# A change to a kernel

A Trainium2 kernel in Tile for eight cores. Each change is traced through the code before it is run; then its result is given, and at the end why.

## The inputs

From the reference program:

~~~python
kernel_name = 'mk_prb_d1_jaxref_r8_12c2d6'
~~~

The reference program's inputs, by name, type and shape, before any split over the cores:

~~~text
L0_attn_hidden_states: bfloat16 [4, 512, 512]
L0_attn_Wq: bfloat16 [4096, 512]
L0_attn_Wk: bfloat16 [1024, 512]
L0_attn_Wv: bfloat16 [1024, 512]
L0_attn_Wo: bfloat16 [512, 4096]
L0_attn_Wg: bfloat16 [4096, 512]
L0_attn_Win: bfloat16 [32, 512]
L0_attn_dt_bias: bfloat16 [32]
L0_attn_A_log_bias: bfloat16 [32]
L0_attn_gnorm_w: bfloat16 [128]
L0_ffn_router_w: bfloat16 [512, 16]
L0_ffn_router_b: bfloat16 [16]
L0_ffn_router_bias: bfloat16 [16]
L0_ffn_ew1: bfloat16 [16, 512, 128]
L0_ffn_eb1: bfloat16 [16, 128]
L0_ffn_ew2: bfloat16 [16, 512, 128]
L0_ffn_eb2: bfloat16 [16, 128]
L0_ffn_ew3: bfloat16 [16, 128, 512]
L0_ffn_eb3: bfloat16 [16, 512]
L0_ffn_sw1: bfloat16 [512, 256]
L0_ffn_sb1: bfloat16 [256]
L0_ffn_sw2: bfloat16 [512, 256]
L0_ffn_sb2: bfloat16 [256]
L0_ffn_sw3: bfloat16 [256, 512]
L0_ffn_sb3: bfloat16 [512]
~~~

## The kernel

This version passes the check below.

~~~python
import ml_dtypes
import numpy as np
import concourse.bass as bass
from concourse import mybir
from concourse.libnrt import PhysicalAddress
from concourse.replica_groups import get_dma_mask_from_physical, logical_to_physical_core_id
BF = mybir.dt.bfloat16
F32 = mybir.dt.float32
ALU = mybir.AluOpType
ACT = mybir.ActivationFunctionType
AX = mybir.AxisListType
GROUP = [list(range(8))]
def input_shard_spec():
    seq = ("core_a", "core_b")
    a = "L0_attn_"
    f = "L0_ffn_"
    return {
        a + "hidden_states": (seq, None, None),
        a + "Wq": ("hbm", None),
        a + "Wk": ("hbm", None),
        a + "Wv": ("hbm", None),
        a + "Wg": ("hbm", None),
        a + "Win": ("hbm", None),
        a + "dt_bias": ("hbm",),
        a + "A_log_bias": ("hbm",),
        a + "Wo": (None, "hbm"),
        f + "ew1": ("hbm", None, None),
        f + "ew2": ("hbm", None, None),
        f + "ew3": ("hbm", None, None),
        f + "eb1": ("hbm", None),
        f + "eb2": ("hbm", None),
        f + "eb3": ("hbm", None),
        f + "sw1": (None, "hbm"),
        f + "sw2": (None, "hbm"),
        f + "sb1": ("hbm",),
        f + "sb2": ("hbm",),
        f + "sw3": ("hbm", None),
    }
def _tables():
    inv = 1.0 / 10000.0 ** (np.arange(0, 128, 2, dtype=np.float32) / 128)
    ang = np.arange(512, dtype=np.float32)[None, :] * inv[:, None]
    cos = np.concatenate([np.cos(ang), np.cos(ang)], 0)
    sin = np.concatenate([np.sin(ang), -np.sin(ang)], 0)
    ident = np.eye(128, dtype=np.float32)
    ones = np.ones((128, 128), np.float32)
    mask = np.where(np.arange(128)[None, :] >= np.arange(128)[:, None], 0.0, -1e30).astype(np.float32)
    hot = np.zeros((128, 16, 16), np.float32)
    for h in range(16):
        hot[:, h, h] = 1.0 / 128
    sel = np.zeros((128, 16, 128), np.float32)
    for h in range(16):
        for r in (h, 32 + h, 64 + h):
            sel[r, h, :] = 1.0
    ca = np.concatenate([ident, ones, mask, hot.reshape(128, -1)], 1)
    cb = np.concatenate([cos, sin], 1)
    return [t.astype(ml_dtypes.bfloat16) for t in (ca, cb, sel.reshape(128, -1))] + [ident]
def kernel(tc, ins, outs):
    nc = tc.nc
    out = outs[0]
    I = {k.replace("L0_attn_", "").replace("L0_ffn_", ""): v for k, v in ins.items()}
    ca_np, cb_np, sel_np, id_np = _tables()
    ca_d = nc.inline_tensor(ca_np, name="ca_tab")
    cb_d = nc.inline_tensor(cb_np, name="cb_tab")
    sel_d = nc.inline_tensor(sel_np, name="sel_tab")
    id_d = nc.inline_tensor(id_np, name="id_tab")
    pid = nc.sync.partition_id()
    half = pid % 2
    NOSYNC = mybir.DependencyInfo(mybir.DependencyClass.NoSync, mybir.DependencyReason.DATA)
    sp_last = [None]
    def sp(ins_):
        if sp_last[0] is not None:
            tc.add_manual_dep(ins_.ins, sp_last[0].ins.name, NOSYNC, reason="sp order")
        sp_last[0] = ins_
        return ins_
    phase = {"ln": [], "silu": [], "ln2": []}
    def act(ph, *a, **k):
        ins_ = nc.scalar.activation(*a, **k)
        if ph == "silu":
            prev = phase["ln"] if not phase["silu"] else phase["silu"][:1]
        elif ph == "ln2":
            prev = phase["silu"] if not phase["ln2"] else phase["ln2"][:1]
        else:
            prev = phase["ln"][:1]
        for p in prev:
            tc.add_manual_dep(ins_.ins, p.ins.name, NOSYNC, reason="act table order")
        phase[ph].append(ins_)
        return ins_
    with (
        tc.tile_pool(name="const", bufs=1) as cp,
        tc.tile_pool(name="ov", bufs=1) as ov,
        tc.tile_pool(name="work", bufs=2) as wp,
        tc.tile_pool(name="psmm", bufs=3, space=bass.MemoryType.PSUM) as pmm,
        tc.tile_pool(name="pssc", bufs=2, space=bass.MemoryType.PSUM) as psc,
        tc.tile_pool(name="psy", bufs=2, space=bass.MemoryType.PSUM) as psy,
        tc.tile_pool(name="pso", bufs=1, space=bass.MemoryType.PSUM) as pso,
    ):
        def mm_tile(dt=F32, shape=(128, 512)):
            return pmm.tile(list(shape), dt, tag="mm", name="mm")
        x = cp.tile([128, 4, 512], BF, name="x")
        xv = I["hidden_states"][0].rearrange("(t p) d -> p t d", p=128)
        nc.scalar.dma_start(out=x[:, 0:2], in_=xv[:, 0:2])
        nc.gpsimd.dma_start(out=x[:, 2:4], in_=xv[:, 2:4])
        eps = cp.tile([128, 1], F32, name="eps")
        nc.vector.memset(eps[:], 1e-5)
        warm = cp.tile([128, 512], BF, name="warm")
        nc.vector.memset(warm[:], 0.0)
        wps = pso.tile([128, 512], F32, tag="o", name="wps")
        for i in range(16):
            nc.tensor.matmul(wps[:], warm[:, 0:128], warm[:], start=True, stop=True)
        ca = cp.tile([128, 640], BF, name="ca")
        nc.scalar.dma_start(out=ca[:], in_=ca_d[:, :])
        ld0 = nc.scalar.preload_act_table_set("natural_log_exp_and_others")
        phase["ln"].append(ld0)
        ident, ones, mask = (ca[:, 128 * i:128 * i + 128] for i in range(3))
        hot = ca[:, 384:640].rearrange("p (h m) -> p h m", h=16)
        WinT = cp.tile([128, 4, 16], BF, name="WinT")
        sp(nc.sync.dma_start_transpose(out=WinT[:], in_=I["Win"][:, :]))
        WkT = ov.tile([128, 4, 512], BF, name="WkT", offset=40960)
        sp(nc.sync.dma_start_transpose(out=WkT[:], in_=I["Wk"][:, :]))
        cb = cp.tile([128, 1024], BF, name="cb")
        nc.gpsimd.dma_start(out=cb[:], in_=cb_d[:, :])
        cosT, sinS = cb[:, 0:512], cb[:, 512:1024]
        idf = cp.tile([128, 128], F32, name="idf")
        nc.gpsimd.dma_start(out=idf[:], in_=id_d[:, :])
        dtb = cp.tile([16, 2], BF, name="dtb")
        nc.gpsimd.dma_start(out=dtb[:, 0:1], in_=I["dt_bias"][:].unsqueeze(1))
        nc.gpsimd.dma_start(out=dtb[:, 1:2], in_=I["A_log_bias"][:].unsqueeze(1))
        sel = cp.tile([128, 2048], BF, name="sel")
        nc.gpsimd.dma_start(out=sel[:], in_=sel_d[:, :])
        sel3 = sel[:].rearrange("p (h j) -> p h j", h=16)
        rw = cp.tile([128, 4, 16], BF, name="rw")
        nc.gpsimd.dma_start(out=rw[:], in_=I["router_w"][:, :].rearrange("(k p) e -> p k e", p=128))
        rb = cp.tile([128, 2, 16], BF, name="rb")
        nc.gpsimd.dma_start(out=rb[:, 0, :], in_=I["router_b"][:].partition_broadcast(128))
        nc.gpsimd.dma_start(out=rb[:, 1, :], in_=I["router_bias"][:].partition_broadcast(128))
        xT = ov.tile([128, 4, 512], BF, name="xT", offset=36864)
        sp(nc.sync.dma_start_transpose(out=xT[:], in_=I["hidden_states"][0]))
        WvT = ov.tile([128, 4, 512], BF, name="WvT", offset=45056)
        sp(nc.sync.dma_start_transpose(out=WvT[:], in_=I["Wv"][:, :]))
        WqT = []
        WgT = []
        WoT = []
        def load_t(lst, name, g, pool, src, **k):
            t = pool.tile([128, 4, 512], BF, name=f"{name}{g}", **k)
            sp(nc.sync.dma_start_transpose(out=t[:], in_=src))
            lst.append(t)
        for g in range(4):
            load_t(WqT, "WqT", g, ov, I["Wq"][g * 512:(g + 1) * 512, :], offset=g * 4096)
        w1 = ov.tile([128, 9, 4, 128], BF, name="w1", offset=61440)
        w2 = ov.tile([128, 9, 4, 128], BF, name="w2", offset=70656)
        w3 = cp.tile([128, 9, 512], BF, name="w3")
        for t, s in ((w1, "sw1"), (w2, "sw2")):
            sp(nc.sync.dma_start(out=t[:, 8], in_=I[s][:, :].rearrange("(k p) i -> p k i", p=128)))
        sp(nc.sync.dma_start(out=w3[:, 8], in_=I["sw3"][:, :]))
        for t, e in ((w1, "ew1"),):
            sp(nc.sync.dma_start(out=t[:, 0:8].rearrange("p e k i -> p (e k) i"),
                                 in_=I[e][:, :, :].rearrange("e (k p) i -> p (e k) i", p=128)))
        for t, e in ((w2, "ew2"),):
            sp(nc.sync.dma_start(out=t[:, 0:8].rearrange("p e k i -> p (e k) i"),
                                 in_=I[e][:, :, :].rearrange("e (k p) i -> p (e k) i", p=128)))
        sp(nc.sync.dma_start(out=w3[:, 0:8], in_=I["ew3"][:, :, :].rearrange("e i d -> i e d")))
        brow = cp.tile([19, 128], BF, name="brow")
        nc.gpsimd.dma_start(out=brow[0:8, :], in_=I["eb1"][:, :])
        nc.gpsimd.dma_start(out=brow[8:9, :], in_=I["sb1"][:].unsqueeze(0))
        nc.gpsimd.dma_start(out=brow[9:17, :], in_=I["eb2"][:, :])
        nc.gpsimd.dma_start(out=brow[17:18, :], in_=I["sb2"][:].unsqueeze(0))
        nc.gpsimd.dma_start(out=brow[18:19, :], in_=I["gnorm_w"][:].unsqueeze(0))
        eb3a = cp.tile([9, 512], BF, name="eb3a")
        nc.gpsimd.dma_start(out=eb3a[0:8, :], in_=I["eb3"][:, :])
        nc.gpsimd.dma_start(out=eb3a[8:9, :], in_=I["sb3"][:].unsqueeze(0))
        G3 = cp.tile([96, 512], BF, name="G3")
        nc.vector.memset(G3[:], 0.0)
        gl = cp.tile([9, 512], BF, name="gl")
        nc.vector.memset(gl[:], 0.5)
        st = cp.tile([128, 4, 6], F32, name="st")
        mv = cp.tile([128, 4, 2], F32, name="mv")
        rs = cp.tile([128, 4], F32, name="rs")
        nm = cp.tile([128, 4], F32, name="nm")
        nmr = cp.tile([128, 4], F32, name="nmr")
        xn = ov.tile([128, 4, 512], BF, name="xn", offset=32768)
        xnT = cp.tile([128, 4, 512], BF, name="xnT")
        for t in range(4):
            nc.vector.bn_stats(out=st[:, t], in_=x[:, t])
            nc.vector.bn_aggr(out=mv[:, t], in_=st[:, t])
            if t % 2 == 1:
                ts = slice(t - 1, t + 1)
                act("ln", rs[:, ts], mv[:, ts, 1], ACT.Ln, bias=eps[:, 0:1])
                act("ln", rs[:, ts], rs[:, ts], ACT.Exp, scale=-0.5)
                nc.vector.tensor_scalar(out=nm[:, ts], in0=mv[:, ts, 0], scalar1=-1.0, scalar2=None, op0=ALU.mult)
                nc.vector.tensor_tensor(out=nmr[:, ts], in0=nm[:, ts], in1=rs[:, ts], op=ALU.mult)
                for tt in (t - 1, t):
                    nc.vector.tensor_scalar(out=xn[:, tt], in0=x[:, tt], scalar1=rs[:, tt:tt + 1], scalar2=nmr[:, tt:tt + 1], op0=ALU.mult, op1=ALU.add)
                for tt in (t - 1, t):
                    tp = mm_tile(BF, (128, 4, 128))
                    for k in range(4):
                        nc.tensor.transpose(tp[:, k], xn[:, tt, k * 128:(k + 1) * 128], ident)
                    nc.vector.tensor_copy(out=xnT[:, :, tt * 128:(tt + 1) * 128], in_=tp[:])
        def proj(ps, lhs, rhs):
            for k in range(4):
                nc.tensor.matmul(ps, lhs(k), rhs(k), start=(k == 0), stop=(k == 3))
        zp = psy.tile([16, 512], F32, tag="y", name="zp")
        proj(zp[:], lambda k: WinT[:, k, :], lambda k: xnT[:, k, :])
        z = ov.tile([16, 512], F32, name="z", offset=49152)
        dtbf = cp.tile([16, 2], F32, name="dtbf")
        nc.vector.tensor_copy(out=dtbf[:], in_=dtb[:])
        nA = cp.tile([16, 1], F32, name="nA")
        act("ln", nA[:], dtbf[:, 1:2], ACT.Exp)
        nc.vector.tensor_scalar(out=z[:], in0=zp[:], scalar1=dtbf[:, 0:1], scalar2=None, op0=ALU.add)
        za = ov.tile([16, 512], F32, name="za", offset=51200)
        nc.vector.scalar_tensor_tensor(out=za[:], in0=z[:], scalar=-1.0, in1=z[:], op0=ALU.mult, op1=ALU.min)
        act("ln", za[:], za[:], ACT.Exp)
        act("ln", za[:], za[:], ACT.Ln, bias=1.0)
        dt = ov.tile([16, 512], F32, name="dt", offset=53248)
        nc.vector.scalar_tensor_tensor(out=dt[:], in0=z[:], scalar=0.0, in1=za[:], op0=ALU.max, op1=ALU.add)
        gg = z
        nc.vector.tensor_scalar(out=gg[:], in0=dt[:], scalar1=nA[:, 0:1], scalar2=-1.0, op0=ALU.mult, op1=ALU.mult)
        rst = ov.tile([16, 4, 128], F32, name="rst", offset=55296)
        nc.vector.memset(rst[:], 1.0)
        nc.vector.memset(rst[:, :, 0:1], 0.0)
        G = ov.tile([16, 512], F32, name="G", offset=57344)
        nc.vector.tensor_tensor_scan(out=G[:], data0=rst[:].rearrange("p a b -> p (a b)"), data1=gg[:], initial=0.0, op0=ALU.mult, op1=ALU.add)
        ld = za
        nc.vector.tensor_scalar(out=ld[:], in0=dt[:], scalar1=1e-30, scalar2=None, op0=ALU.max)
        act("ln", ld[:], ld[:], ACT.Ln)
        nc.vector.tensor_tensor(out=ld[:], in0=ld[:], in1=G[:], op=ALU.subtract)
        ldp = psy.tile([128, 4, 16], F32, tag="y", name="ldp")
        for c in range(4):
            nc.tensor.transpose(ldp[:, c], ld[:, c * 128:(c + 1) * 128], idf[0:16, 0:16])
        nG = cp.tile([128, 4, 16], F32, name="nG")
        nc.vector.tensor_copy(out=nG[:], in_=ldp[:])
        Gr = ov.tile([16, 512], F32, name="Gr", offset=59392)
        nc.vector.tensor_copy(out=G3[0:16, :], in_=G[:])
        nc.vector.tensor_tensor(out=Gr[:], in0=G[:], in1=G3[0:16, :], op=ALU.subtract)
        nc.vector.tensor_copy(out=G3[32:48, :], in_=Gr[:])
        Gm = cp.tile([16, 512], BF, name="Gm")
        nc.vector.tensor_copy(out=Gm[:], in_=Gr[:])
        nc.vector.tensor_tensor(out=Gr[:], in0=Gr[:], in1=Gm[:], op=ALU.subtract)
        nc.vector.tensor_copy(out=G3[64:80, :], in_=Gr[:])
        eg16 = cp.tile([16, 512], BF, name="eg16")
        act("ln", eg16[:], G[:], ACT.Exp)
        egd = nc.dram_tensor("eg_dram", [16, 512], BF)
        sp(nc.sync.dma_start(out=egd[:, :], in_=eg16[:]))
        eG = ov.tile([128, 16, 384], BF, name="eG", offset=32768)
        def rope(ps, dst, adder):
            nc.scalar.activation(dst, ps[:], ACT.Copy)
            t1 = wp.tile([128, 512], BF, name="t1", tag="t1")
            nc.vector.tensor_tensor(out=t1[:], in0=dst, in1=cosT, op=ALU.mult)
            t2 = wp.tile([128, 512], BF, name="t2", tag="t2")
            nc.vector.tensor_tensor(out=t2[0:64], in0=dst[64:128], in1=sinS[64:128], op=ALU.mult)
            nc.vector.tensor_tensor(out=t2[64:128], in0=dst[0:64], in1=sinS[0:64], op=ALU.mult)
            adder.tensor_tensor(out=dst, in0=t1[:], in1=t2[:], op=ALU.add)
        kT = cp.tile([128, 4, 512], BF, name="kT")
        ktok = cp.tile([128, 4, 3, 128], BF, name="ktok")
        vt = cp.tile([128, 4, 512], BF, name="vt")
        for g in range(4):
            ps = mm_tile()
            proj(ps[:], lambda k: WkT[:, k, g * 128:(g + 1) * 128], lambda k: xnT[:, k, :])
            rope(ps, kT[:, g, :], nc.vector)
        for t in range(4):
            ps = mm_tile()
            proj(ps[:], lambda k: xnT[:, k, t * 128:(t + 1) * 128], lambda k: WvT[:, k, :])
            nc.scalar.activation(vt[:, t], ps[:], ACT.Copy)
        lg = psy.tile([128, 4, 16], F32, tag="y", name="lg")
        for t in range(4):
            proj(lg[:, t], lambda k: xT[:, k, t * 128:(t + 1) * 128], lambda k: rw[:, k, :])
        csp = psy.tile([128, 16], F32, tag="y", name="csp")
        proj(csp[:], lambda k: ones, lambda k: rw[:, k, :])
        cs = cp.tile([128, 16], F32, name="cs")
        nc.vector.tensor_copy(out=cs[:], in_=csp[:])
        L = cp.tile([128, 4, 16], F32, name="L")
        rbf = cp.tile([128, 2, 16], F32, name="rbf")
        nc.vector.tensor_copy(out=rbf[:], in_=rb[:])
        for t in range(4):
            nc.vector.scalar_tensor_tensor(out=L[:, t], in0=cs[:], scalar=nm[:, t:t + 1], in1=lg[:, t], op0=ALU.mult, op1=ALU.add)
            nc.vector.scalar_tensor_tensor(out=L[:, t], in0=L[:, t], scalar=rs[:, t:t + 1], in1=rbf[:, 0], op0=ALU.mult, op1=ALU.add)
        r4 = cp.tile([128, 4], F32, name="r4")
        nc.vector.tensor_reduce(out=r4[:], in_=L[:], axis=AX.X, op=ALU.max)
        bc4 = lambda t: t.unsqueeze(2).to_broadcast([128, 4, 16])
        nc.vector.tensor_tensor(out=L[:], in0=L[:], in1=bc4(r4[:]), op=ALU.subtract)
        act("ln", L[:], L[:], ACT.Exp)
        nc.vector.tensor_reduce(out=r4[:], in_=L[:], axis=AX.X, op=ALU.add)
        nc.vector.reciprocal(out=r4[:], in_=r4[:])
        S = cp.tile([128, 4, 16], F32, name="S")
        nc.vector.tensor_tensor(out=S[:], in0=L[:], in1=bc4(r4[:]), op=ALU.mult)
        nc.vector.tensor_tensor(out=S[:], in0=S[:], in1=rbf[:, 1].unsqueeze(1).to_broadcast([128, 4, 16]), op=ALU.add)
        gm = cp.tile([128, 4, 4], F32, name="gm")
        nc.vector.tensor_reduce(out=gm[:], in_=S[:].rearrange("p t (g e) -> p (t g) e", g=4), axis=AX.X, op=ALU.max)
        mx = cp.tile([128, 4, 2], F32, name="mx")
        mn = cp.tile([128, 4, 2], F32, name="mn")
        nc.vector.tensor_tensor(out=mx[:], in0=gm[:, :, 0:2], in1=gm[:, :, 2:4], op=ALU.max)
        nc.vector.tensor_tensor(out=mn[:], in0=gm[:, :, 0:2], in1=gm[:, :, 2:4], op=ALU.min)
        th = cp.tile([128, 4, 2], F32, name="th")
        nc.vector.tensor_tensor(out=th[:, :, 0], in0=mx[:, :, 0], in1=mx[:, :, 1], op=ALU.min)
        nc.vector.tensor_tensor(out=th[:, :, 1], in0=mn[:, :, 0], in1=mn[:, :, 1], op=ALU.max)
        nc.vector.tensor_tensor(out=th[:, :, 0], in0=th[:, :, 0], in1=th[:, :, 1], op=ALU.max)
        kp = cp.tile([128, 4, 4], F32, name="kp")
        nc.vector.tensor_tensor(out=kp[:], in0=gm[:], in1=th[:, :, 0:1].to_broadcast([128, 4, 4]), op=ALU.is_lt)
        nc.vector.tensor_scalar(out=kp[:], in0=kp[:], scalar1=-1e30, scalar2=None, op0=ALU.mult)
        Sm = cp.tile([128, 4, 16], F32, name="Sm")
        nc.vector.tensor_tensor(out=Sm[:].rearrange("p t (g e) -> p (t g) e", g=4), in0=S[:].rearrange("p t (g e) -> p (t g) e", g=4),
                                in1=kp[:].rearrange("p t g -> p (t g)").unsqueeze(2).to_broadcast([128, 16, 4]), op=ALU.add)
        m8 = cp.tile([128, 4, 8], F32, name="m8")
        for t in range(4):
            nc.vector.max(out=m8[:, t], in_=Sm[:, t])
        nc.vector.tensor_tensor(out=Sm[:], in0=Sm[:], in1=m8[:, :, 1:2].to_broadcast([128, 4, 16]), op=ALU.is_ge)
        nc.vector.tensor_tensor(out=S[:], in0=S[:], in1=Sm[:], op=ALU.mult)
        gp = psy.tile([16, 512], F32, tag="y", name="gp")
        for t in range(4):
            nc.tensor.transpose(gp[:, t * 128:(t + 1) * 128], S[:, t], idf[:])
        gT = cp.tile([16, 512], BF, name="gT")
        nc.vector.tensor_copy(out=gT[:], in_=gp[:])
        gd = nc.dram_tensor("gate_dram", [16, 512], BF)
        sp(nc.sync.dma_start(out=gd[:, :], in_=gT[:]))
        sp(nc.sync.dma_start(out=gl[0:8, :], in_=gd[bass.ds(half * 8, 8), :]))
        gb = ov.tile([128, 8, 512], BF, name="gb", offset=45056)
        sp(nc.sync.dma_start(out=gb[:], in_=gd[bass.ds(half * 8, 8), :].partition_broadcast(128)))
        sp(nc.sync.dma_start(out=eG[:], in_=egd[:, 128:512].partition_broadcast(128)))
        for g in range(4):
            load_t(WgT, "WgT", g, ov, I["Wg"][g * 512:(g + 1) * 512, :], offset=16384 + g * 4096)
        for g in range(4):
            load_t(WoT, "WoT", g, cp, I["Wo"][:, g * 512:(g + 1) * 512])
        Pd = cp.tile([128, 4, 16, 128], BF, name="Pd")
        q = cp.tile([128, 16, 512], BF, name="q")
        def q_head(h):
            g = h // 4
            ps = mm_tile()
            proj(ps[:], lambda k: WqT[g][:, k, (h % 4) * 128:(h % 4 + 1) * 128], lambda k: xnT[:, k, :])
            rope(ps, q[:, h, :], nc.gpsimd)
            gbp = psc.tile([128, 512], F32, tag="sc", name="gbp")
            nc.tensor.matmul(gbp[:], sel3[0:96, h, :], G3[:], start=True, stop=False)
            nc.tensor.matmul(gbp[:].rearrange("p (c i) -> p c i", c=4), ident, mask.unsqueeze(1).to_broadcast([128, 4, 128]), start=False, stop=True)
            for c in range(4):
                act("ln", Pd[:, c, h, :], gbp[:, c * 128:(c + 1) * 128], ACT.Exp, bias=nG[:, c, h:h + 1])
        for h in range(4):
            q_head(h)
        bp = psy.tile([128, 19], BF, tag="y", name="bp")
        nc.tensor.transpose(bp[:], brow[:], ident[0:19, 0:19])
        bc = cp.tile([128, 19], F32, name="bc")
        nc.vector.tensor_copy(out=bc[:], in_=bp[:])
        gnc = bc[:, 18:19]
        for h in range(4, 16):
            q_head(h)
            if h % 4 == 0 or h == 15:
                for g in (3 if h == 15 else h // 4 - 1,):
                    tp = mm_tile(BF, (128, 3, 128))
                    for c in range(3):
                        nc.tensor.transpose(tp[:, c], kT[:, g, c * 128:(c + 1) * 128], ident)
                    nc.vector.tensor_copy(out=ktok[:, g], in_=tp[:])
        acc = [psc.tile([128, 512], F32, tag="sc", name="acc"), psc.tile([128, 512], F32, tag="sc", name="acc"),
               psy.tile([128, 512], F32, tag="y", name="acc"), psy.tile([128, 512], F32, tag="y", name="acc")]
        us = {}
        def hidden(e):
            u = wp.tile([128, 512], BF, name="u", tag="u")
            p1 = mm_tile()
            proj(p1[:], lambda k: w1[:, e, k, :], lambda k: xnT[:, k, :])
            s1 = wp.tile([128, 512], BF, name="s1", tag="s1")
            act("silu", s1[:], p1[:], ACT.Silu, bias=bc[:, e:e + 1])
            if e < 8:
                nc.vector.tensor_tensor(out=s1[:], in0=s1[:], in1=gb[:, e], op=ALU.mult)
            p2 = mm_tile()
            proj(p2[:], lambda k: w2[:, e, k, :], lambda k: xnT[:, k, :])
            nc.vector.scalar_tensor_tensor(out=u[:], in0=p2[:], scalar=bc[:, 9 + e:10 + e], in1=s1[:], op0=ALU.add, op1=ALU.mult)
            us[e] = u
        def down(e, last):
            for c in range(4):
                nc.tensor.matmul(acc[c][:], us[e][:, c * 128:(c + 1) * 128], w3[:, e, :], start=(e == 8), stop=last)
        ld1 = nc.scalar.preload_act_table_set("silu_and_others")
        for p in phase["ln"]:
            tc.add_manual_dep(ld1.ins, p.ins.name, NOSYNC, reason="act table order")
        phase["silu"].append(ld1)
        hidden(8)
        prev = 8
        for e in range(8):
            hidden(e)
            down(prev, False)
            prev = e
        for c in range(4):
            nc.tensor.matmul(acc[c][:], gl[:, c * 128:(c + 1) * 128], eb3a[:], start=False, stop=False)
        down(prev, True)
        base = [ov.tile([128, 512], F32, name=f"base{c}", offset=45056 + 2048 * c) for c in range(4)]
        for c in range(4):
            nc.vector.scalar_tensor_tensor(out=base[c][:], in0=x[:, c], scalar=0.5, in1=acc[c][:], op0=ALU.mult, op1=ALU.add)
        sg = ov.tile([128, 16, 512], BF, name="sg", offset=0)
        yg = sg
        St = ov.tile([128, 4, 2, 512], BF, name="St", offset=53248)
        def gate(h):
            ps = mm_tile()
            proj(ps[:], lambda k: WgT[h // 4][:, k, (h % 4) * 128:(h % 4 + 1) * 128], lambda k: xnT[:, k, :])
            act("silu", sg[:, h, :], ps[:], ACT.Silu)
        def attn(g, c):
            cl = slice(c * 128, (c + 1) * 128)
            hs = slice(4 * g, 4 * g + 4)
            sc = psc.tile([128, 4, 128], F32, tag="sc", name="sc")
            nc.tensor.matmul(sc[:], kT[:, g, cl], q[:, hs, cl], start=True, stop=True)
            Pm = wp.tile([128, 4, 128], BF, name="Pm", tag="Pm")
            nc.vector.tensor_tensor(out=Pm[:], in0=sc[:], in1=Pd[:, c, hs, :], op=ALU.mult)
            if c < 3:
                xw = wp.tile([128, 4, 128], BF, name="xw", tag="xw")
                nc.gpsimd.tensor_tensor(out=xw[:], in0=vt[:, c, g * 128:(g + 1) * 128].unsqueeze(1).to_broadcast([128, 4, 128]),
                                        in1=Pd[:, c, hs, 127:128].to_broadcast([128, 4, 128]), op=ALU.mult)
                cps = mm_tile()
                nc.tensor.matmul(cps[:], ktok[:, g, c, :], xw[:].rearrange("p h e -> p (h e)"), start=True, stop=True)
                new, old = St[:, g, c % 2], St[:, g, (c + 1) % 2]
                if c == 0:
                    nc.scalar.activation(new, cps[:], ACT.Copy)
                else:
                    sd = wp.tile([128, 4, 128], BF, name="sd", tag="sd")
                    nc.gpsimd.tensor_tensor(out=sd[:], in0=old.rearrange("p (h e) -> p h e", h=4),
                                            in1=eG[:, hs, c * 128 - 1:c * 128].to_broadcast([128, 4, 128]), op=ALU.mult)
                    nc.vector.tensor_tensor(out=new, in0=cps[:], in1=sd[:].rearrange("p h e -> p (h e)"), op=ALU.add)
            yp = psy.tile([128, 4, 128], F32, tag="y", name="yp")
            nc.tensor.matmul(yp[:], vt[:, c, g * 128:(g + 1) * 128], Pm[:], start=True, stop=(c == 0))
            if c > 0:
                old = St[:, g, (c + 1) % 2]
                qd = wp.tile([128, 4, 128], BF, name="qd", tag="qd")
                nc.vector.tensor_tensor(out=qd[:], in0=q[:, hs, cl], in1=eG[:, hs, c * 128 - 128:c * 128], op=ALU.mult)
                for j in range(4):
                    nc.tensor.matmul(yp[:, j], old[:, j * 128:(j + 1) * 128], qd[:, j, :], start=False, stop=(j == 3))
            nc.scalar.activation(q[:, hs, cl], yp[:], ACT.Square)
            ysb = wp.tile([128, 4, 128], BF, name="ysb", tag="ysb")
            nc.scalar.activation(ysb[:], yp[:], ACT.Copy)
            nc.vector.tensor_tensor(out=sg[:, hs, cl], in0=ysb[:], in1=sg[:, hs, cl], op=ALU.mult)
        every = [ov.tile([128, 8, 512], BF, name=f"every{c}", offset=(16384, 24576, 61440, 69632)[c]) for c in range(4)]
        part = [cp.tile([128, 512], BF, name=f"part{c}") for c in range(4)]
        lnr = cp.tile([16, 512], F32, name="lnr")
        rstd = cp.tile([16, 512], BF, name="rstd")
        def norm(c):
            cl = slice(c * 128, (c + 1) * 128)
            ssp = pso.tile([16, 128], F32, tag="o", name="ssp")
            for h in range(16):
                nc.tensor.matmul(ssp[:], hot[:, h, :], q[:, h, cl], start=(h == 0), stop=(h == 15))
            act("ln2", lnr[:, cl], ssp[:], ACT.Ln, bias=eps[0:16, 0:1])
            act("ln2", rstd[:, cl], lnr[:, cl], ACT.Exp, scale=-0.5)
        def scale(c):
            cl = slice(c * 128, (c + 1) * 128)
            for g in range(4):
                hs = slice(4 * g, 4 * g + 4)
                rbp = mm_tile(F32, (128, 4, 128))
                for j in range(4):
                    nc.tensor.matmul(rbp[:, j], sel3[0:16, 4 * g + j, :], rstd[:, cl], start=True, stop=True)
                nc.vector.scalar_tensor_tensor(out=yg[:, hs, cl], in0=rbp[:], scalar=gnc, in1=sg[:, hs, cl], op0=ALU.mult, op1=ALU.mult)
        def project(c):
            cl = slice(c * 128, (c + 1) * 128)
            op = psc.tile([128, 512], F32, tag="sc", name="op")
            for h in range(16):
                nc.tensor.matmul(op[:], yg[:, h, cl], WoT[h // 4][:, h % 4, :], start=(h == 0), stop=(h == 15))
            nc.vector.tensor_tensor(out=part[c][:], in0=op[:], in1=base[c][:], op=ALU.add)
        def exchange(c):
            cl = slice(c * 128, (c + 1) * 128)
            for arm in tc.SwitchCoreId([mybir.EngineType.Pool], n=128):
                me = arm.logical
                r = me % 8
                phys = [logical_to_physical_core_id(me - r + t) for t in (r, 0)]
                dst = PhysicalAddress.from_phys(phys[1])
                cc.remote_dma(every[c][:, r, :], part[c][:], remote_sem=cc.sems[c], pid=dst.pnc, routing_id=dst.rid,
                              dma_engine_mask=get_dma_mask_from_physical(*phys))
                if r == 0:
                    total = sum(
                        get_dma_mask_from_physical(logical_to_physical_core_id(me + t), phys[0]).bit_count() for t in range(8))
                    cc.wait_inc(cc.sems[c], total, acquire=[every[c][:]])
            ev = every[c][:].rearrange("p (s t) f -> p s t f", t=2)
            nc.vector.tensor_tensor(out=ev[:, :, 0], in0=ev[:, :, 0], in1=ev[:, :, 1], op=ALU.add)
            nc.sync.dma_start(out=out[:, cl, :].rearrange("s p d -> p s d"), in_=ev[:, :, 0])
        for h in range(4):
            gate(h)
        for g in range(3):
            for c in range(4):
                attn(g, c)
                gate(4 * g + 4 + c)
        ld2 = nc.scalar.preload_act_table_set("natural_log_exp_and_others")
        for p in phase["silu"]:
            tc.add_manual_dep(ld2.ins, p.ins.name, NOSYNC, reason="act table order")
        phase["ln2"].append(ld2)
        for c in range(4):
            attn(3, c)
            norm(c)
        for c in range(4):
            nc.gpsimd.memset(every[c][:], 0.0)
        with tc.collective(replica_groups=GROUP, shared_outs=[t[:] for t in every], sems=4) as cc:
            scale(0)
            for c in range(4):
                if c < 3:
                    scale(c + 1)
                project(c)
                exchange(c)
~~~

## The check

Each version is built for the chip and then run in the instruction-level simulator with its race detector on. The run must end, and the outputs must be finite and agree with the reference within bounds. A version can fail by a data race, a semaphore race, a deadlock, NaN or inf, wrong values, a read of memory that it has not written, or a refusal by the build. The simulator fills memory that was never written with NaN and refuses most reads of bytes that still belong to an earlier tile. Tile gives a tile its slot at its first write; tiles of one tag take their slots in the order in which the code first writes them, while other ready work may be reordered; a deadlock over slots is found when the kernel is built.

## Change 1, to the kernel above

~~~diff
--- before.py
+++ after.py
@@ -474,8 +474,6 @@
         for c in range(4):
             attn(3, c)
             norm(c)
-        for c in range(4):
-            nc.gpsimd.memset(every[c][:], 0.0)
         with tc.collective(replica_groups=GROUP, shared_outs=[t[:] for t in every], sems=4) as cc:
             scale(0)
             for c in range(4):
~~~

### Trace

1. The diff has one hunk. It removes the loop `for c in range(4): nc.gpsimd.memset(every[c][:], 0.0)` that stood after the last `attn(3, c)`/`norm(c)` pair and before `with tc.collective(...)`. It touches the four tiles `every[0..3]`, bf16 [128, 8, 512], in pool `ov`. No semaphore, tag, shape or PSUM bank changes.

2. Bytes of the tiles. Each is 8·512·2 = 8192 bytes per partition. `every[0]` is 16384..24576, `every[1]` 24576..32768, `every[2]` 61440..69632, `every[3]` 69632..77824. Earlier owners are WgT0 and WgT1 (4096 each from 16384) under `every[0]`, and WgT2 and WgT3 under `every[1]`. `w1` (9·4·128·2 = 9216 bytes, 61440..70656) lies under `every[2]` and the start of `every[3]`, and `w2` (70656..79872) under the rest of `every[3]`. Space does not change.

3. Remaining writers of `every[c]`. With the memset gone, the text holds `cc.remote_dma(every[c][:, r, :], part[c][:], ...)`, then the in-place `nc.vector.tensor_tensor(out=ev[:, :, 0], in0=ev[:, :, 0], in1=ev[:, :, 1], ...)`. The second is itself a reader, so it cannot supply its own inputs.

4. Where does the remote write land? `phys = [logical_to_physical_core_id(me - r + t) for t in (r, 0)]` gives the sender `me` and the target `me - r`. For me = 0: r = 0, target 0, slot 0. For me = 3: r = 3, target 0, slot 3. For me = 7: r = 7, target 0, slot 7. All eight slots are filled on core 0, and no DMA names core 1 to 7 as target.

5. Core 0, trip c = 0. Slots 0..7 arrive from the eight cores, and `cc.wait_inc(cc.sems[c], total, acquire=[every[c][:]])` waits for the sum of the eight mask bit counts. The add then reads slots (0,1), (2,3), (4,5), (6,7), all written. Trip c = 3 is the same on `sems[3]`. The leader's data is fully supplied without zeros, since each slot is overwritten in full: 512 columns on 128 partitions from `part[c]`.

6. Could a peer's write reach core 0 while `gate` still reads WgT or `hidden` still reads `w1`? The memset used to be a local write that waited for the old readers. Now the guard would be the entry of the collective with `shared_outs`, whose handling of ready signals is not in the printed lines. This stays open as a possible race and is not needed for what follows.

7. Cores 1 to 7, trip c = 0. The switch arm issues the send, and `if r == 0:` is false, so there is no wait and no acquire. After the switch, outside any condition on the core, `ev = every[c][:].rearrange(...)` is read by the vector add on every core. Its in0 is slots 0, 2, 4, 6 and its in1 slots 1, 3, 5, 7. On core 1 none of these was written under the name `every[0]`. Before the change the memset had written zeros to all of them.

8. Does something else make those bytes valid on cores 1 to 7? `every` is bound only by the `ov.tile(...)` list. `part[c]` is another buffer, and the collective's argument `shared_outs` names the tiles but shows no data movement into them locally. The old content at 16384 is WgT0's transposed weights: finite bytes, but another tile's. For c = 2 and 3 the content is that of `w1` and `w2`. The read is thus of bytes that still belong to an earlier tile, not of blank SBUF filled with NaN.

9. Does the output on those cores spare them? `nc.sync.dma_start(out=out[:, cl, :]..., in_=ev[:, :, 0])` also runs everywhere. Whether non-leader outputs are compared does not matter, since the vector read comes first and the simulator refuses it wherever it happens.

10. Neighbours of the removed code. On the Pool queue, the last `xw`/`sd` products of `attn(3, c)` are now followed by the remote sends, with no memset between. Each send depends on `part[c]`, written by `project(c)`, so that dependency is unaffected. The semaphore totals are untouched: both sides still use the same masks. No wait cycle is added.

11. Weighing. The leader's early-arrival race is only possible and rests on unseen ordering. A builder refusal of a shared tile without an earlier local write is also possible, but no printed line states it. The read on cores 1 to 7 of `every[0]`, never written there and lying over WgT0 and WgT1, happens on every schedule. The forecast is a refused read of another tile's bytes at the first add in `exchange(0)`.

Verdict before the run: it reads memory that it has not written, or goes out of bounds (chance of passing: 6 in 100).

### Result

The version read memory that it had not written, or went out of bounds.

~~~text
concourse.bass_interp.WorkerFailure: Worker process crashed during simulation: 7 (exit code 1), 8 (exit code 1)
Worker 7 raised RuntimeError: Attempt to read data for sbuf tensor every0_980 (id: 142) accessed memory that's potentially conflicting with
- WgT0_445 (line 144, id: 75)
- WgT1_447 (line 144, id: 76)
~~~

## Why change 1 failed

Another version passed the same check. Against the failing version:

~~~diff
--- before.py
+++ after.py
@@ -461,12 +461,15 @@
             ev = every[c][:].rearrange("p (s t) f -> p s t f", t=2)
             nc.vector.tensor_tensor(out=ev[:, :, 0], in0=ev[:, :, 0], in1=ev[:, :, 1], op=ALU.add)
             nc.sync.dma_start(out=out[:, cl, :].rearrange("s p d -> p s d"), in_=ev[:, :, 0])
+        z_d = nc.inline_tensor(np.zeros((1, 4096), ml_dtypes.bfloat16), name="z_tab")
         for h in range(4):
             gate(h)
         for g in range(3):
             for c in range(4):
                 attn(g, c)
                 gate(4 * g + 4 + c)
+        for c in (2, 3, 0, 1):
+            sp(nc.sync.dma_start(out=every[c][:].rearrange("p r f -> p (r f)"), in_=z_d[0, :].partition_broadcast(128)))
         ld2 = nc.scalar.preload_act_table_set("natural_log_exp_and_others")
         for p in phase["silu"]:
             tc.add_manual_dep(ld2.ins, p.ins.name, NOSYNC, reason="act table order")
~~~

The message names a read of `every0_980` conflicting with `WgT0_445` and `WgT1_447`. `exchange` sends every core's `part[c]` only to the leader, because `phys[1]` is `me - r`. Yet after the switch every core runs `nc.vector.tensor_tensor(out=ev[:, :, 0], in0=ev[:, :, 0], in1=ev[:, :, 1], op=ALU.add)`.

On the seven other cores nothing has written `every[0]`. Its bytes 16384 to 24576 were last filled as WgT0 (16384 to 20480) and WgT1 (20480 to 24576). The deciding rule, from the stated check and the message, is that for most reads, this vector add's among them, a tile's bytes must be written under its own name before they are read. A wait for the leader's count would write nothing locally.

In the first passing kernel `nc.gpsimd.memset(every[c][:], 0.0)` was that write. The repair restores it with `z_d` and the `sp(nc.sync.dma_start(...))` loop over `(2, 3, 0, 1)`, which zeroes all four tiles on every core before the collective. This cures the undefined read.

On a chip (not run) the leader's eight slots would still be filled by the sends. The other cores would write sums of old weights to their `out` in place of zeros, and whether anything uses those outputs is not printed. Harm is therefore unclear.

The trace in hindsight. The forecast was right. Step 7 decided it: the add stands outside `if r == 0:`, and only the leader's slots are ever filled. Step 8 picked another tile's bytes over NaN, and step 2's ranges (4096 bytes per WgT tile, 8192 per `every` tile) give exactly the pair in the message. Step 5 is wrong in one clause: `cc.wait_inc` executes no wait itself. It declares the count, and the add waits for it as a later reader of the acquired tile. Step 7's "no wait and no acquire" holds only inside those arms: at the join the other cores' count is padded up to the leader's, and that padding writes no data. Neither point touches the forecast, and the other steps stand. Steps 6 and 11 leave open whether a peer's send could reach the leader's tile before its old readers finish; they rest on the collective's unprinted entry. The result does not settle that. The passing version again has a local write of each tile before the collective, as the memset was, but its pass says nothing about the entry alone. The builder refusal weighed in step 11 did not occur: the version reached simulation.

To carry over. When a zero fill of a receive buffer is removed, check each core separately: if only the leader receives but every core reads the buffer after the switch, the fill is the other cores' only write, even where the leader's slots are all overwritten.
